# A change to a kernel

A Trainium2 kernel in raw Bass. Each change is traced through the code before it is run; then its result is given, and at the end why.

## The inputs

The reference program's inputs, by name, type and shape:

~~~text
x: float32 [4096, 128]
adj: float32 [4096, 4096]
L0_gnn_W: float32 [128, 128]
L0_gnn_b: float32 [128]
L1_gnn_W_msg: float32 [128, 128]
L1_gnn_b_msg: float32 [128]
L1_gnn_W_ih: float32 [384, 128]
L1_gnn_W_hh: float32 [384, 128]
L1_gnn_b_ih: float32 [384]
L1_gnn_b_hh: float32 [384]
L2_gnn_W_in: float32 [128, 128]
L2_gnn_W_out: float32 [128, 128]
L3_gnn_t: float32 [1]
L3_gnn_alpha: float32 [1]
L3_gnn_W: float32 [128, 128]
L3_gnn_b: float32 [128]
~~~

## The kernel

This version passes the check below. Parts that the changes do not touch are left out, as marked.

~~~python
import concourse.bass as bass
from concourse import mybir
from contextlib import ExitStack
import itertools
N = 4096
F = 128
P = 128
GC = 1024
NG = N // GC
GB = GC // P
NB = N // P
JB = 2
VU = GC // (JB * P)
NU = NB // JB
BANK = 512
CH = GC // BANK
CB = BANK // P
RAW = 7
HIGH = 6
PRODUCT_LAG = 6
EPS = 1e-5
L0, L1, L2, L2T, L3 = range(5)
LAYER = [0, 1, 2, 2, 3]
SWEEP_ORDER = ("0F 0F 0F 0S 0F 10 0S 0S 0S 0V 0S 0V 0D 1V 0V 0S 10 0D 0S 1S 0V 0V 0D 10 1S 0D 1S 10 20 1V 20 20 30 1S 30 1S 2S 1V 1S 20 1S 21 21 1V 21 2S 30 1V 30 2S 21 31 2V 31 2S 31 31 2V 2S 32 2V 3V 32 3S 32 3S 32 3S")
PARTS = ([(g, [k]) for g in range(2) for k in range(VU)] + [(2, [0, 1]), (2, [2, 3])] + [(3, [0, 1, 2, 3])])
SUMS_ON = {"S": "rows by act", "V": "rows by dve", "F": "rows by fold"}
HELD = VU
def first_summed(i):
    return i + ("%dF" % i in SWEEP_ORDER)
# ... lines 30 to 41 left out
        elif what in SUMS_ON:
# ... lines 43 to 46 left out
PASSES = [[(2, 2, [L0]), (3, 3, [L0]), (2, 3, [L0]), (1, 1, [L0]), (1, 3, [L0, L1]), (1, 2, [L0, L1]), (0, 3, [L0, L1]), (0, 2, [L0, L1]), (0, 1, [L0]), (0, 1, [L1])], [(2, 3, [L1]), (3, 2, [L1]), (0, 0, [L1]), (2, 1, [L1]), (1, 1, [L1]), (1, 0, [L1]), (2, 2, [L1]), (2, 0, [L1, L2]), (3, 0, [L1, L2]), (3, 3, [L1]), (3, 1, [L1, L2])], [(3, 1, [L2T]), (3, 0, [L2T]), (3, 2, [L2T]), (2, 0, [L2T]), (2, 1, [L2T]), (3, 3, [L2T]), (3, 2, [L2]), (3, 3, [L2]), (2, 3, [L2T]), (2, 2, [L2T]), (2, 2, [L2]), (2, 1, [L2]), (2, 3, [L2, L3]), (1, 2, [L2T]), (1, 1, [L2T]), (1, 2, [L2]), (1, 3, [L2T]), (1, 0, [L2T]), (1, 1, [L2]), (1, 2, [L3]), (1, 3, [L2]), (1, 3, [L3]), (1, 0, [L2]), (0, 3, [L2T]), (0, 0, [L2T]), (0, 1, [L2T]), (0, 2, [L2T]), (0, 1, [L2, L3]), (0, 2, [L2, L3]), (0, 3, [L2]), (0, 0, [L2]), (0, 3, [L3])], [(3, 3, [L3]), (3, 1, [L3]), (1, 1, [L3]), (1, 0, [L3]), (3, 2, [L3]), (3, 0, [L3]), (2, 2, [L3]), (0, 0, [L3]), (2, 1, [L3]), (2, 0, [L3])]]
def visits():
    out, seen = [], set()
    for g, j, products in itertools.chain(*PASSES):
        first = products != [L2T] and (g, j) not in seen
        if first:
            seen.add((g, j))
        out.append((g, j, products, "cols" if first else ""))
    return out
VISITS = visits()
SWEEP = len(sweep())
LOADS = sweep() + [(g, j, k, products, sums) for g, j, products, sums in VISITS for k in range(VU)]
UNITS = len(LOADS)
ALL = sorted((g, j, k) for g in range(NG) for j in range(NG) for k in range(VU))
for _p in (L0, L1, L2, L2T, L3):
    assert sorted((g, j, k) for g, j, k, ps, _ in LOADS if _p in ps) == ALL
for _kind in ("rows", "cols"):
    assert sorted((g, j, k) for g, j, k, _, sums in LOADS if sums.startswith(_kind)) == ALL
COLUMNS_DONE = 1 + max(unit for unit, load in enumerate(LOADS) if load[4] == "cols")
PART_OF = {(g, k): n for n, (g, ks) in enumerate(PARTS) for k in ks}
SUMMED = [[u for u in range(SWEEP) if LOADS[u][0] == g and LOADS[u][2] in ks and LOADS[u][4] in (SUMS_ON["S"], SUMS_ON["V"])]
          for g, ks in PARTS]
PART_END = [1 + max(us) for us in SUMMED]
FIRST_PART = [min(n for n, (g, _) in enumerate(PARTS) if g == i) for i in range(NG)]
LAST_PART = [max(n for n, (g, _) in enumerate(PARTS) if g == i) for i in range(NG)]
assert PART_END == sorted(PART_END)
SHARED = [[u for u in range(SWEEP) if LOADS[u][0] == g and LOADS[u][4] == "rows"] for g in range(NG)]
FOLDS = [[u for u in range(SWEEP) if LOADS[u][0] == g and LOADS[u][4] == SUMS_ON["F"]] for g in range(NG)]
SHARED_END = [1 + max(us, default=-1) for us in SHARED]
assert SHARED_END[1:] == sorted(SHARED_END[1:])
SUMS_ENDED = [{how: sum(load[4] == how for load in LOADS[:end]) for how in SUMS_ON.values()} for end in PART_END]
def slots():
    out, used, held_by = [], [-1] * (RAW + HELD), [-1] * HELD
    for unit, (g, j, k, products, sums) in enumerate(LOADS):
# ... lines 81 to 93 left out
SLOT = slots()
LOADED = [unit for unit in range(UNITS) if LOADS[unit][4] != "held"]
def landings(unit):
    return sum(SLOT[u] == SLOT[unit] for u in LOADED if u <= unit)
def last_use_before(unit):
    return max((u for u in range(unit) if SLOT[u] == SLOT[unit]), default=None)
def same_kind_before(unit):
    return sum(load[4] == LOADS[unit][4] for load in LOADS[:unit])
PASS_ENDS = [SWEEP + VU * sum(len(p) for p in PASSES[:n]) for n in range(len(PASSES) + 1)]
SAVED_AFTER = {(L1, 3, 2)}
class Run:
    def __init__(self, p, g, first):
        self.p, self.g, self.first, self.last = p, g, first, first
    @property
    def closed(self):
        return self.last + 1
def runs():
    out, open_run = [], {}
    for v, (g, j, k, products, _) in enumerate(LOADS):
# ... lines 113 to 126 left out
    before = [None, None]
# ... lines 128 to 134 left out
RUNS = runs()
HANDED_ON = {r.before: r for r in sorted(RUNS, key=lambda r: r.first)
             if r.before is not None and r.first == r.before.closed and r.before.last >= SWEEP}
OPENED_BY_CHUNK = {r.first for r in HANDED_ON.values()}
CLOSED_BY_CHUNK = {r.last for r in HANDED_ON} | {UNITS - 1}
LAST_RUN = max(RUNS, key=lambda r: r.last)
assert LAST_RUN.p == L3 and LOADS[UNITS - 1][3] == [L3] and UNITS - 1 not in OPENED_BY_CHUNK
HANDED_NO = {r: n for n, r in enumerate(sorted(HANDED_ON, key=lambda r: (r.last, HANDED_ON[r].p, r.p)) + [LAST_RUN])}
TURN_AT = {L1: 0, L3: 0}
PROJECT_AT = {L0: 2, L2: 3, L2T: 1, L3: 4}
SPLIT_WEIGHTS_AT = 19
SELF_LOW_AT = 3
MSG_LOW_AT = 3
MSG_AT = 1
GATES_AT = (3, 6)
MIX_AT = 9
TAKE_AT = 2
TAKE_LATER = {(L2, 1, False): -3, (L2T, 3, False): -1, (L3, 1, True): 1, (L1, 1, True): -1, (L0, 1, False): -1, (L3, 3, False): -3, (L3, 2, False): 2, (L0, 0, False): 1, (L2T, 1, False): 1, (L2, 3, False): 2, (L2, 0, False): -1, (L2, 0, True): 1, (L2T, 3, True): -1, (L3, 0, True): 2, (L3, 2, True): -1, (L2T, 2, True): 1, (L3, 3, True): -1, (L2T, 1, True): -1, (L1, 0, True): -1, (L1, 2, False): -2, (L3, 0, False): 1}
SCALE_AT = {L2: 6, L2T: 6, L3: 7}
HIGH_AT = {L0: 9, L1: 16, L2: 14}
ACT_NORM_AT = {L1: (16, 16), L2: (12, 13)}
ACT_MSG_AT = 3
ACT_GATES_AT = (6, 9)
ACT_NEW_AT = (7, 10)
OWN_AT = {L1: 0, L3: -5}
ADD_OWN_AT = (1, 2)
LAST_OWN_AT = (-4, -3, -1)
RESIDUAL_AT = {L0: 5, L1: 12, L2: 6, L2T: 6, L3: 7}
STATS_AT = {L0: (5, 5), L1: (12, 13), L2: (6, 6)}
NORM_AT = {L0: 7, L1: 14, L2: 9}
LOW_AT = {L0: 8, L1: 16, L2: 14}
DVE_NEW_AT = (6, 9)
DVE_MIX_AT = (7, 10)
DEGREES_AT = 25
ROW_STATS_AT = (1, 2, 2, -2)
ROW_COPY_AT = (18, 3, 2, 1)
ROW_SPREAD_AT = (0, 3, 2, 1)
ROW_BASE_AT = (3, 4, 4, 2)
PART_SUM_AT = [3, 1, 1, 0, 3, 1, 2, 0, 0, 0, 1]
PART_HIGH_AT = [0, 1, 2, 2, 5, 5, 2, 2, 2, 3, 3]
PART_LOW_AT = [2, 1, 2, 1, 1, 4, 2, 3, 3, 3, 3]
ROW_BASE = [max(PART_END[FIRST_PART[g]] - 1, SHARED_END[g] + ROW_BASE_AT[g]) for g in range(NG)]
PART_SUM = [max(PART_END[n] + PART_SUM_AT[n], ROW_BASE[g]) for n, (g, _) in enumerate(PARTS)]
for _at in ([0] * len(PARTS), PART_HIGH_AT, PART_LOW_AT):
    assert sorted(range(len(PARTS)), key=lambda n: (PART_SUM[n] + _at[n], n)) == list(range(len(PARTS)))
BIAS_AT = [SWEEP + at for at in (27, 27, 6, 12)]
# ... lines 181 to 183 left out
X_AFTER = (4, 1, 36, 38)
PARAMS_AFTER = 60
SPAN = {L0: 3, L1: 11, L2: 5, L2T: 1, L3: 1}
TAIL = 19
class Epilogue:
    def __init__(self, run, start):
        self.run, self.p, self.g, self.start = run, run.p, run.g, start
        run.epilogue = self
def epilogues():
    out, free = [], 0
    for r in sorted((r for r in RUNS if r.final), key=lambda r: (r.last, r.p)):
        out.append(Epilogue(r, max(r.closed, free)))
        free = out[-1].start + SPAN[r.p]
    return out
EPILOGUES = epilogues()
def shifts_before(k):
    return sum(NORM_OF[LAYER[e.p] + 1, e.g] < k for e in EPILOGUES if e.p in ACT_NORMED)
def before(e, products):
    return sum(x.p in products for x in EPILOGUES[:EPILOGUES.index(e)])
PROJ = (L0, L2, L2T, L3)
SELF = (L1, L3)
ACT_SCALED = (L2, L2T, L3)
ACT_NORMED = (L1, L2)
NORM = (L0, L1, L2)
NORM_OF = {}
# ... lines 209 to 211 left out
SPLIT_NO = {}
for _u in range(UNITS):
    if LOADS[_u][3]:
        SPLIT_NO[_u] = len(SPLIT_NO)
def splits_before(unit):
    return sum(u < unit for u in SPLIT_NO)
def takes(on_vector):
    out = {}
    for r in sorted(RUNS, key=lambda r: (take_unit(r), r.last, not r.final, r.p)):
        if r.has_partial == on_vector:
            out[r] = len(out)
    return out
def take_unit(r):
    start = r.epilogue.start if r.final and r.p != L1 else r.closed
    return start + TAKE_AT + TAKE_LATER.get((r.p, r.g, r.final), 0)
ACT_TAKES, DVE_TAKES = takes(False), takes(True)
W0, WMSG, WIH, WHH, WIN, WOUT, W3 = 0, 1, 2, 5, 8, 9, 10
NPAR = 11
WEIGHT = {L0: W0, L2: WIN, L2T: WOUT, L3: W3}
BR0, BR3 = 0, 1
BMSG, BIH, BHH = 0, 1, 4
NCOL = 7
def build_gnn(nc, x_in, a_rows, a_cols, params, rows, alpha, out):
    F32, F32R = mybir.dt.float32, mybir.dt.float32r
    ACT = mybir.ActivationFunctionType
    ALU = mybir.AluOpType
    AX = mybir.AxisListType
    ctx = ExitStack()
    with ctx:
        def sb(name, shape, dt=F32):
            return ctx.enter_context(nc.sbuf_tensor(name, shape, dt))
        def sem(name):
            return ctx.enter_context(nc.semaphore(name))
        with nc.sbuf_tensor("raw", [P, RAW, JB * GC], F32) as raw:
            pass
        a_low = sb("a_low", [P, RAW, JB * GC], F32R)
        a_high = sb("a_high", [P, HIGH, GC], F32R)
        x = sb("x", [P, NB, F])
        with nc.sbuf_tensor("held", [P, HELD, JB * GC], F32) as held:
            pass
        with nc.sbuf_tensor("held_low", [P, HELD, JB * GC], F32R) as held_low:
            pass
        h_high = [None, sb("h_high1", [P, NB, F], F32R)]
        h_low = [None, sb("h_low1", [P, NB, F], F32R)]
        h_high[0] = sb("h_high0", [P, NB, F], F32R)
        h_low[0] = sb("h_low0", [P, NB, F], F32R)
        partial = [sb(f"partial{i}", [P, GC]) for i in range(NG)]
        with nc.sbuf_tensor("par", [P, NPAR * P + NCOL], F32) as par:
# ... lines 260 to 265 left out
        with nc.sbuf_tensor("ybuf", [P, 2 * GC], F32) as ybuf:
# ... lines 267 to 306 left out
        acc = ctx.enter_context(nc.psum_tensor("acc", [P, 2, GC], F32))
        E = ctx.enter_context(nc.psum_tensor("E", [P, 4, BANK], F32))
        def landed_in(unit):
            slot = SLOT[unit]
            return raw[:, slot, :] if slot < RAW else held[:, slot - RAW, :]
        def low_in(unit):
            slot = SLOT[unit]
            return a_low[:, slot, :] if slot < RAW else held_low[:, slot - RAW, :]
        def bank(i):
            return E[:, i, :]
        def banks(i):
            return E[:, i:i + 2, :].rearrange("p a b -> p (a b)")
        def row_bank(g):
            return 2 * (g % 2)
        def row_sums(g):
            return bank(row_bank(g))[:, 0:GB]
        def part(n):
            g, ks = PARTS[n]
            return slice(g * GB + ks[0] * JB, g * GB + (ks[-1] + 1) * JB)
        def w(i):
            return par[:, bass.ts(i, P)]
        def gate_high(i):
            return gates_high[:, bass.ts(i - WIH, P)]
        def gate_low(i):
            return par_low[:, bass.ts(i, P)]
        def group(t, g):
            return t[:, g * GB:(g + 1) * GB, :]
        halves = [range(GB // 2), range(GB // 2, GB)]
        def pieces(e):
            if e.run is LAST_RUN:
                return [(True, range(0, CB)), (False, range(CB, GB))]
            return [(False, range(GB))]
        def blocks(flat):
            return flat.rearrange("p (b f) -> p b f", f=F)
        def partial_of(p, g):
            return partial[g - 2 if p == L2 else g]
# ... lines 343 to 348 left out
        act_half = sem("act_half")
        dve_half = sem("dve_half")
        pe_high = sem("pe_high")
        pe_half = sem("pe_half")
        first_chunk_closed = sem("first_chunk_closed")
        act_take = sem("act_take")
        dve_take = sem("dve_take")
        act_summed = sem("act_summed")
        dve_summed = sem("dve_summed")
# ... lines 358 to 393 left out
        msg_low_ready = sem("msg_low_ready")
        gate_weights = sem("gate_weights")
        projected = sem("projected")
        first_projected = sem("first_projected")
        scaled = sem("scaled")
        first_scaled = sem("first_scaled")
        biased = sem("biased")
        x_new = sem("x_new")
        first_x_new = sem("first_x_new")
        msg_done = sem("msg_done")
        msg_ready = sem("msg_ready")
        gates_done = sem("gates_done")
# ... lines 406 to 415 left out
        def wait(eng, semaphore, count):
            if count > 0:
                eng.wait_ge(semaphore, count)
        def sum_taken(eng, run, chunk=CH - 1):
            if run.has_partial:
                wait(eng, dve_take, CH * DVE_TAKES[run] + chunk + 1)
            else:
                wait(eng, act_take, CH * ACT_TAKES[run] + chunk + 1)
        def sum_closed(eng, run, chunk):
            if chunk == 0 and run in HANDED_NO:
                eng.wait_ge(first_chunk_closed, HANDED_NO[run] + 1)
            else:
                eng.wait_ge(pe_half, JB * splits_before(run.closed))
        def first_run(p, g):
            return next(r for r in RUNS if (r.p, r.g) == (p, g))
        def final_run(p, g):
            return next(r for r in RUNS if (r.p, r.g) == (p, g) and r.final)
        def partial_free(eng, r):
            if r.p == L1 and not r.has_partial:
                sum_taken(eng, final_run(L0, r.g))
            elif r.p == L2:
                wait(eng, msg_done, r.g - 2 + 1)
            elif r.p == L3 and r.g == 2:
                wait(eng, msg_done, 3)
            elif r.p == L3:
                sum_taken(eng, final_run(L2, 3 if r.g == 1 else 2))
        def workspace_free(eng, e):
            wait(eng, projected, before(e, PROJ))
            wait(eng, mix_turned, before(e, (L1,)))
        block = ctx.enter_context(nc.Block())
        @block.sync
        def _(sp):
            for n, unit in enumerate(LOADED):
# ... lines 449 to 456 left out
                if old is not None:
                    if LOADS[old][3]:
                        sp.wait_ge(pe_half, JB * (SPLIT_NO[old] + 1))
                    elif LOADS[old][4] == SUMS_ON["S"]:
                        sp.wait_ge(act_summed, same_kind_before(old) + 1)
                    else:
                        sp.wait_ge(dve_summed, same_kind_before(old) + 1)
                if SLOT[unit] >= RAW:
                    assert unit < SWEEP
                sp.dma_start(landed_in(unit), source).then_inc(landed[SLOT[unit]], 16)
                if n in X_AFTER:
                    i = X_AFTER.index(n)
                    sp.dma_start(group(x, i), group(x_in, i)).then_inc(x_loaded[i], 16)
                if n == PARAMS_AFTER:
                    sp.dma_start(par[:, :], params).then_inc(params_in, 16)
                    for r in range(2):
                        sp.dma_start(brow[:, r, :], rows[r:r + 1, :].partition_broadcast(P)).then_inc(rows_in, 16)
                    sp.dma_start(alpha_col[:, :], alpha.partition_broadcast(P)).then_inc(rows_in, 16)
            for e in EPILOGUES:
                if e.p == L3:
                    for first, blocks_of in pieces(e):
                        if first:
                            sp.wait_ge(first_x_new, 1)
                        else:
                            sp.wait_ge(x_new, before(e, PROJ) + 1)
                        mine = slice(e.g * GB + blocks_of.start, e.g * GB + blocks_of.stop)
                        sp.dma_start(out[:, mine, :], x[:, mine, :]).then_inc(stored, 16)
            sp.wait_ge(stored, 16 * sum(len(pieces(e)) for e in EPILOGUES if e.p == L3))
        @block.gpsimd
        def _(pool):
# ... lines 487 to 492 left out
            def reciprocal_std(k):
                pool.wait_ge(var_ready, k + 1)
                nc.gpsimd.tensor_tensor(rstd[:, :], veps[:, :], mhalf[:, 0:GB], ALU.pow).then_inc(rstd_ready, 1)
# ... lines 496 to 508 left out
        def _(act):
# ... lines 510 to 512 left out
            def normalize(k, g, half):
                act.wait_ge(shift_ready, shifts_before(k) + 1)
                act.wait_ge(part_done, len(PARTS))
                wait(act, h_ready, k)
                for b in halves[half]:
                    last = nc.scalar.activation(tn[:, bass.ts(b, F)], x[:, g * GB + b, :], ACT.Relu,
                                                scale=rstd[:, b:b + 1], bias=shift[:, b:b + 1])
                if half == 1:
                    last.then_inc(normed, 1)
            def high_part(k, layer, g):
                act.wait_ge(normed, k + 1)
                nc.scalar.activation(group(h_high[layer % 2], g), blocks(tn), ACT.Relu).then_inc(high_ready, 1)
# ... lines 525 to 537 left out
            def take(r):
# ... lines 539 to 544 left out
                for c in range(CH):
# ... lines 546 to 550 left out
                    else:
                        nc.scalar.copy(target[:, mine], acc[:, r.bank, mine]).then_inc(act_take, 1)
            def take_self(e):
                act.wait_ge(self_turned, before(e, SELF) + 1)
                workspace_free(act, e)
                wait(act, gates_done, CH * before(e, (L1,)))
                nc.scalar.copy(self_high[:, :], banks(2)).then_inc(selfT_high, 1)
                nc.scalar.copy(hsT, banks(2)).then_inc(selfT_ready, 1)
            def scale_projection(e):
                wait(act, x_new, before(e, PROJ))
                act.wait_ge(degrees_done, 2 if e.p == L2T else 1)
                for first, blocks_of in pieces(e):
                    if first:
                        act.wait_ge(first_projected, 1)
                    else:
                        act.wait_ge(projected, before(e, PROJ) + 1)
                    for b in blocks_of:
                        last = nc.scalar.activation(upd[:, bass.ts(b, F)], bank(b // CB)[:, bass.ts(b % CB, P)], ACT.Copy,
                                                    scale=scale[e.p][:, e.g * GB + b:e.g * GB + b + 1])
                    last.then_inc(first_scaled if first else scaled, 1)
            def message(e):
                act.wait_ge(msg_done, before(e, (L1,)) + 1)
                wait(act, projected, before(e, PROJ))
                wait(act, gates_done, CH * before(e, (L1,)))
                nc.scalar.activation(msg_high[:, :], banks(0), ACT.Relu, bias=cols[:, BMSG:BMSG + 1]).then_inc(msg_ready, 1)
                nc.scalar.activation(msgT, banks(0), ACT.Relu, bias=cols[:, BMSG:BMSG + 1]).then_inc(msg_ready, 1)
            def gates(q):
                act.wait_ge(gates_done, q + 1)
                wait(act, mixed, q)
                nc.scalar.activation(gate_r, bank(2), ACT.Sigmoid, bias=gbias[:, 0:1]).then_inc(r_ready, 1)
                nc.scalar.activation(gate_z, bank(3), ACT.Sigmoid, bias=gbias[:, 1:2]).then_inc(z_ready, 1)
            def new_state(q):
                act.wait_ge(new_sum, q + 1)
                nc.scalar.activation(new_n, new_n, ACT.Tanh, bias=cols[:, BIH + 2:BIH + 3]).then_inc(n_ready, 1)
            def epilogue(e, at):
                if at == TAKE_AT and e.p == L1:
                    take_self(e)
                if e.p in ACT_SCALED and at == SCALE_AT[e.p]:
                    scale_projection(e)
                if e.p == L1:
                    if at == ACT_MSG_AT:
                        message(e)
                    for c in range(CH):
                        q = CH * before(e, (L1,)) + c
                        if at == ACT_GATES_AT[c]:
                            gates(q)
                        if at == ACT_NEW_AT[c]:
                            new_state(q)
                if e.p in ACT_NORMED:
                    for half in range(2):
                        if at == ACT_NORM_AT[e.p][half]:
                            normalize(before(e, NORM), e.g, half)
                if e.p in NORM and at == HIGH_AT[e.p]:
                    high_part(before(e, NORM), LAYER[e.p] + 1, e.g)
# ... lines 605 to 640 left out
        def _(dve):
            done = [0]
            def step(ins):
                done[0] += 1
                ins.then_inc(small, 1)
                dve.wait_ge(small, done[0])
# ... lines 647 to 660 left out
            def normalize(k, g):
                dve.wait_ge(rstd_ready, k + 1)
                for b in range(GB):
                    last = nc.vector.tensor_scalar(tn[:, bass.ts(b, F)], x[:, g * GB + b, :], mv[:, b, 0:1],
                                                   rstd[:, b:b + 1], ALU.subtract, ALU.mult)
                last.then_inc(normed, 1)
            def mean_shift(k):
                dve.wait_ge(rstd_ready, k + 1)
                nc.vector.scalar_tensor_tensor(out=shift[:, :], in0=mv[:, :, 0], scalar=-1.0, in1=rstd[:, :],
                                               op0=ALU.mult, op1=ALU.mult).then_inc(shift_ready, 1)
            def low_part(k, layer, g):
                dve.wait_ge(high_ready, k + 1)
                nc.vector.scalar_tensor_tensor(out=group(h_low[layer % 2], g), in0=blocks(tn), scalar=0.0,
                                               in1=group(h_high[layer % 2], g).bitcast(F32),
                                               op0=ALU.max, op1=ALU.subtract).then_inc(h_ready, 1)
            def own(e):
                layer = LAYER[e.p] % 2
                dve.wait_ge(h_ready, NORM_OF[LAYER[e.p], e.g] + 1)
                wait(dve, self_turned, before(e, SELF))
                wait(dve, mixed, CH * before(e, (L1,)))
                if e.p == L3:
                    wait(dve, projected, before(e, (L0, L2, L2T)))
                nc.vector.tensor_tensor(blocks(hsT if e.p == L3 else upd), group(h_high[layer], e.g).bitcast(F32),
                                        group(h_low[layer], e.g).bitcast(F32), ALU.add).then_inc(own_ready, 1)
            def add_own(e):
                dve.wait_ge(self_turned, before(e, SELF) + 1)
                if e.run.has_partial:
                    sum_taken(dve, first_run(e.p, e.g))
                    target = partial_of(e.p, e.g)[:, :]
                else:
                    sum_taken(dve, e.run)
                    target = y
                nc.vector.scalar_tensor_tensor(out=target, in0=banks(2), scalar=one_m_a[:, 0:1], in1=target,
                                               op0=ALU.mult, op1=ALU.add).then_inc(self_added, 1)
            def take(r):
# ... lines 696 to 700 left out
                sum_taken(dve, first_run(r.p, r.g))
                if r.p == L3:
                    dve.wait_ge(self_added, before(r.epilogue, (L3,)) + 1)
                for c in range(CH):
                    sum_closed(dve, r, c)
                    mine = bass.ts(c, BANK)
                    if r.p == L3:
                        nc.vector.scalar_tensor_tensor(out=target[:, mine], in0=acc[:, r.bank, mine], scalar=alpha_col[:, 0:1],
                                                       in1=partial_of(r.p, r.g)[:, mine], op0=ALU.mult, op1=ALU.add)\
# ... lines 710 to 713 left out
            def degrees():
                dve.wait_ge(rows_in, 48)
                dve.wait_ge(params_in, 16)
                dve.wait_ge(rows_added, len(PARTS))
                a = alpha_col[:, 0:1]
                step(nc.vector.tensor_tensor(gbias[:, :], cols[:, BIH:BIH + 2], cols[:, BHH:BHH + 2], ALU.add))
# ... lines 720 to 728 left out
            def guarded_reciprocal(deg, sc):
                step(nc.vector.tensor_scalar(flag[:, 0, :], deg[:, :], 0.0, None, ALU.is_gt))
                step(nc.vector.tensor_scalar(flag[:, 1, :], flag[:, 0, :], -1.0, 1.0, ALU.mult, ALU.add))
                step(nc.vector.tensor_tensor(flag[:, 0, :], flag[:, 0, :], deg[:, :], ALU.mult))
                step(nc.vector.tensor_tensor(flag[:, 0, :], flag[:, 0, :], flag[:, 1, :], ALU.add))
                nc.vector.reciprocal(sc[:, :], flag[:, 0, :]).then_inc(degrees_done, 1)
            def split_weights():
                dve.wait_ge(gate_weights, 1)
                nc.vector.tensor_tensor(par_low[:, WIH * P:(WIH + 6) * P], par[:, WIH * P:(WIH + 6) * P],
                                        gates_high[:, :].bitcast(F32), ALU.subtract).then_inc(gate_weights, 1)
            def self_low_part(e):
                dve.wait_ge(selfT_high, before(e, (L1,)) + 1)
                dve.wait_ge(selfT_ready, before(e, (L1,)) + 1)
                wait(dve, gates_done, CH * before(e, (L1,)))
                nc.vector.tensor_tensor(self_low[:, :], hsT, self_high[:, :].bitcast(F32), ALU.subtract).then_inc(selfT_low, 1)
            def message_low_part(e):
                dve.wait_ge(msg_ready, 2 * before(e, (L1,)) + 2)
                nc.vector.tensor_tensor(msg_low, msgT, msg_high[:, :].bitcast(F32), ALU.subtract).then_inc(msg_low_ready, 1)
            def column_degrees():
                dve.wait_ge(act_half, JB * splits_before(COLUMNS_DONE))
                dve.wait_ge(degrees_done, 1)
                step(nc.vector.tensor_reduce(csum[:, :], cpart[:, :, :].rearrange("p g b -> p b g"), AX.X, ALU.add))
                guarded_reciprocal(csum, scale[L2T])
# ... lines 752 to 777 left out
            def part_steps(n, unit):
# ... lines 779 to 795 left out
                if unit == PART_SUM[n] + PART_LOW_AT[n]:
                    dve.wait_ge(part_high, n + 1)
                    nc.vector.scalar_tensor_tensor(
                        out=h_low[0][:, mine, :], in0=blocks(tn)[:, ks[0] * JB:(ks[-1] + 1) * JB, :], scalar=0.0,
                        in1=h_high[0][:, mine, :].bitcast(F32), op0=ALU.max, op1=ALU.subtract).then_inc(part_done, 1)
            def add_bias(g):
                dve.wait_ge(rows_in, 48)
                nc.vector.tensor_tensor(group(x, g), group(x, g),
                                        brow[:, BR0, :].unsqueeze(1).to_broadcast([P, GB, F]), ALU.add)\
                    .then_inc(bias_added, 1)
            def residual(e):
                v = before(e, PROJ)
                xg = group(x, e.g)
                if e.p == L0:
                    dve.wait_ge(projected, v + 1)
                elif e.run is not LAST_RUN:
                    dve.wait_ge(scaled, before(e, ACT_SCALED) + 1)
                if e.p == L0:
                    dve.wait_ge(bias_added, sum(at <= BIAS_AT[e.g] for at in BIAS_AT))
# ... lines 815 to 818 left out
                            scalar=scale[L0][:, e.g * GB + b:e.g * GB + b + 1], in1=xg[:, b, :],
                            op0=ALU.mult, op1=ALU.add)
                elif e.p == L3:
                    for n, (first, blocks_of) in enumerate(pieces(e)):
                        if first:
                            dve.wait_ge(first_scaled, 1)
                        else:
                            dve.wait_ge(scaled, before(e, ACT_SCALED) + 1)
                        mine = slice(blocks_of.start, blocks_of.stop)
                        nc.vector.tensor_tensor(blocks(upd)[:, mine, :], blocks(upd)[:, mine, :],
                                                brow[:, BR3, :].unsqueeze(1).to_broadcast([P, len(blocks_of), F]), ALU.add)\
                            .then_inc(biased, 1)
                        dve.wait_ge(biased, before(e, (L3,)) + n + 1)
                        last = nc.vector.scalar_tensor_tensor(out=xg[:, mine, :], in0=blocks(upd)[:, mine, :], scalar=0.0,
                                                              in1=xg[:, mine, :], op0=ALU.max, op1=ALU.add)
                        if first:
                            last.then_inc(first_x_new, 1)
                else:
                    last = nc.vector.tensor_tensor(xg, xg, blocks(upd), ALU.add)
                last.then_inc(x_new, 1)
                dve.wait_ge(x_new, v + 1)
            def new_state(q):
                dve.wait_ge(r_ready, q + 1)
                nc.vector.scalar_tensor_tensor(out=new_n, in0=bank(0), scalar=cols[:, BHH + 2:BHH + 3], in1=gate_r,
                                               op0=ALU.add, op1=ALU.mult).then_inc(reset_done, 1)
                dve.wait_ge(reset_done, q + 1)
                nc.vector.tensor_tensor(new_n, new_n, bank(1), ALU.add).then_inc(new_sum, 1)
            def mix(q, c):
                dve.wait_ge(n_ready, q + 1)
                nc.vector.tensor_tensor(gate_r, hsT[:, bass.ts(c, BANK)], new_n, ALU.subtract).then_inc(mixing, 1)
                dve.wait_ge(mixing, 2 * q + 1)
                nc.vector.tensor_tensor(gate_r, gate_r, gate_z, ALU.mult).then_inc(mixing, 1)
                dve.wait_ge(mixing, 2 * q + 2)
                nc.vector.tensor_tensor(hsT[:, bass.ts(c, BANK)], gate_r, new_n, ALU.add).then_inc(mixed, 1)
            def gru_residual(e):
                dve.wait_ge(mix_turned, before(e, (L1,)) + 1)
                nc.vector.tensor_tensor(group(x, e.g), group(x, e.g), blocks(banks(2)), ALU.add).then_inc(x_gru, 1)
            def epilogue(e, at):
                if e.p in SELF and at == (LAST_OWN_AT[0] if e.run is LAST_RUN else OWN_AT[e.p]):
                    own(e)
                if e.p == L3 and at == (LAST_OWN_AT[2] if e.run is LAST_RUN else ADD_OWN_AT[e.run.has_partial]):
                    add_own(e)
                if e.p in PROJ and at == RESIDUAL_AT[e.p]:
                    residual(e)
                if e.p == L1:
                    for c in range(CH):
                        q = CH * before(e, (L1,)) + c
                        if at == DVE_NEW_AT[c]:
                            new_state(q)
                        if at == DVE_MIX_AT[c]:
                            mix(q, c)
                    if at == SELF_LOW_AT:
                        self_low_part(e)
                    if at == MSG_LOW_AT:
                        message_low_part(e)
                    if at == RESIDUAL_AT[L1]:
                        gru_residual(e)
                if e.p in NORM:
                    k = before(e, NORM)
                    for half in range(2):
                        if at == STATS_AT[e.p][half]:
                            if e.p == L1:
                                dve.wait_ge(x_gru, before(e, (L1,)) + 1)
                            statistics(k, e.g, half)
                    if at == NORM_AT[e.p]:
                        if e.p in ACT_NORMED:
                            mean_shift(k)
                        else:
                            normalize(k, e.g)
                    if at == LOW_AT[e.p]:
                        low_part(k, LAYER[e.p] + 1, e.g)
# ... lines 890 to 936 left out
        def _(pe):
            pe.wait_ge(consts, 4)
            pe.wait_ge(rounded, 2)
            def fold_rows(g):
                pe.wait_ge(dve_folds, 2 * sum(len(f) for f in FOLDS[:g + 1]))
                for b in range(GB):
                    last = nc.tensor.matmul(row_sums(g)[:, b:b + 1], fold[:, bass.ts(b, P)], ones[:, 0:1],
                                            start=True, stop=True)
                last.then_inc(fold_summed, 1)
            def spread_rows(g):
                pe.wait_ge(row_copied, g)
                for b in range(GB):
                    last = nc.tensor.matmul(row_sums(g)[:, b:b + 1], rrow[:, bass.ts(b, P)], ones[0:1, 0:1],
                                            start=True, stop=True)
                last.then_inc(row_spread, 1)
            def turn_self(e):
                pe.wait_ge(rows_saved, NG)
                pe.wait_ge(own_ready, before(e, SELF) + 1)
                wait(pe, selfT_ready, before(e, (L1,)))
                wait(pe, self_added, before(e, (L3,)))
                wait(pe, z_ready, CH * before(e, (L1,)))
                wait(pe, x_gru, before(e, (L1,)))
                source = hsT if e.p == L3 else upd
                for b in range(GB):
                    last = nc.tensor.transpose(bank(2 + b // CB)[:, bass.ts(b % CB, P)], source[:, bass.ts(b, P)],
                                               ident[:, :])
                last.then_inc(self_turned, 1)
            def project(e):
                wait(pe, x_new, before(e, PROJ))
                wait(pe, new_sum, CH * before(e, (L1,)))
                pe.wait_ge(rows_saved, NG)
                if e.p == L3:
                    pe.wait_ge(self_added, before(e, (L3,)) + 1)
                for first, blocks_of in pieces(e):
                    sum_taken(pe, e.run, 0 if first else CH - 1)
                    source = hsT if e.p == L2 else y
                    for b in blocks_of:
                        last = nc.tensor.matmul(bank(b // CB)[:, bass.ts(b % CB, P)], source[:, bass.ts(b, P)],
                                                w(WEIGHT[e.p]), start=True, stop=True)
                    last.then_inc(first_projected if first else projected, 1)
            def message(e):
                sum_taken(pe, e.run)
                pe.wait_ge(x_new, before(e, PROJ))
                wait(pe, new_sum, CH * before(e, (L1,)))
                for c in range(CH):
                    last = nc.tensor.matmul(bank(c), w(WMSG), partial[e.g][:, bass.ts(c, BANK)], start=True, stop=True)
                last.then_inc(msg_done, 1)
            def gates(e, q, c):
                mine = bass.ts(c, BANK)
                n = before(e, (L1,))
                def three(target, i, high, low, start, stop):
                    nc.tensor.matmul(target, gate_high(i), high[:, mine], start=start, stop=False)
                    nc.tensor.matmul(target, gate_low(i), high[:, mine], start=False, stop=False)
                    return nc.tensor.matmul(target, gate_high(i), low[:, mine], start=False, stop=stop)
# ... lines 991 to 1003 left out
                three(bank(0), WHH + 2, self_high, self_low, True, True)
                three(bank(1), WIH + 2, msg_high, msg_low, True, True).then_inc(gates_done, 1)
            def turn_mix(e):
                pe.wait_ge(mixed, CH * (before(e, (L1,)) + 1))
                for b in range(GB):
                    last = nc.tensor.transpose(bank(2 + b // CB)[:, bass.ts(b % CB, P)], hsT[:, bass.ts(b, P)],
                                               ident[:, :])
                last.then_inc(mix_turned, 1)
            def epilogue(e, at):
                if e.p in SELF and at == (LAST_OWN_AT[1] if e.run is LAST_RUN else TURN_AT[e.p]):
                    turn_self(e)
                if e.p in PROJ and at == PROJECT_AT[e.p]:
                    project(e)
                if e.p == L1:
                    if at == MSG_AT:
                        message(e)
                    for c in range(CH):
                        if at == GATES_AT[c]:
                            gates(e, CH * before(e, (L1,)) + c, c)
                    if at == MIX_AT:
                        turn_mix(e)
            def high_by_chunk(unit, mine):
                g, j, k, _, _ = LOADS[unit]
                s = SPLIT_NO[unit]
                pe.wait_ge(act_half, JB * s + JB)
                for r in sorted(mine, key=lambda r: HANDED_NO.get(r.before, -1) if r.first == unit else -1):
                    for c in range(CH):
# ... lines 1031 to 1084 left out
            def low_by_half(unit, mine):
                g, j, k, _, sums = LOADS[unit]
                s = SPLIT_NO[unit]
                for jb in range(JB):
                    b = j * GB + k * JB + jb
                    pe.wait_ge(dve_half, JB * s + jb + 1)
                    if sums == "rows":
                        last_of_row = unit == SHARED[g][-1] and jb == JB - 1
# ... lines 1093 to 1100 left out
                                                    h_high[LAYER[r.p] % 2][:, b, :], low_in(unit)[:, jb * GC + c * BANK:jb * GC + (c + 1) * BANK],
                                                    start=False, stop=unit == r.last and jb == JB - 1)
                    last.then_inc(pe_half, 1)
            def multiply(unit):
                g, j, k, products, _ = LOADS[unit]
                mine = [r for r in RUNS if r.p in products and r.g == g and r.first <= unit <= r.last]
                for r in mine:
                    if r.p == L0 and (k == 0 or unit < SWEEP):
                        pe.wait_ge(part_done, (PART_OF[j, k] if unit < SWEEP else LAST_PART[j]) + 1)
                    elif r.p != L0 and k == 0:
                        pe.wait_ge(h_ready, NORM_OF[LAYER[r.p], j] + 1)
                    if unit == r.first and r.before is not None and r.before not in HANDED_NO:
                        sum_taken(pe, r.before)
                if unit in OPENED_BY_CHUNK:
                    high_by_chunk(unit, mine)
                else:
                    high_by_half(unit, mine)
                if unit in CLOSED_BY_CHUNK:
                    low_by_chunk(unit, mine)
                else:
                    low_by_half(unit, mine)
            for unit in range(UNITS + TAIL):
# ... lines 1123 to 1128 left out
                    pe.wait_ge(params_in, 16)
                for e in EPILOGUES:
                    epilogue(e, unit - e.start)
                if unit in SPLIT_NO:
                    multiply(unit)
def kernel(**inputs):
    import numpy as np
    import concourse.bacc as bacc
    from concourse.bass_utils import run_bass_kernel_spmd
    def tiles(a):
        return np.ascontiguousarray(
            a.reshape(NU, JB, P, NG, GC).transpose(3, 0, 2, 1, 4).reshape(NG * NU, P, JB * GC))
    a = {k: np.asarray(v) for k, v in inputs.items()}
    params = np.concatenate([
        a["L0_gnn_W"].T, a["L1_gnn_W_msg"].T, a["L1_gnn_W_ih"].T, a["L1_gnn_W_hh"].T, a["L2_gnn_W_in"],
        a["L2_gnn_W_out"], a["L3_gnn_W"].T, a["L1_gnn_b_msg"][:, None], a["L1_gnn_b_ih"].reshape(3, F).T,
        a["L1_gnn_b_hh"].reshape(3, F).T], axis=1)
    arrays = {
        "x_in": np.ascontiguousarray(a["x"].reshape(NB, P, F).transpose(1, 0, 2)), "a_rows": tiles(a["adj"].T), "a_cols": tiles(a["adj"]),
        "params": np.ascontiguousarray(params), "rows": np.stack([a["L0_gnn_b"], a["L3_gnn_b"]]),
        "alpha": a["L3_gnn_alpha"].reshape(1, 1),
    }
    nc = bacc.Bacc("TRN2", target_bir_lowering=False, num_devices=1, dynamic_dma_scratch_size=1024)
    f32 = mybir.dt.float32
    aps = {k: nc.dram_tensor(k, v.shape, f32, kind="ExternalInput").ap() for k, v in arrays.items()}
    out = nc.dram_tensor("out", (P, NB, F), f32, kind="ExternalOutput").ap()
    build_gnn(nc, out=out, **aps)
    r = run_bass_kernel_spmd(nc, [arrays], core_ids=[0])
    return np.ascontiguousarray(r.results[0]["out"].transpose(1, 0, 2)).reshape(N, F)
~~~

## The check

Each version is built for the chip and then run in the instruction-level simulator with its race detector on. The run must end, and the outputs must be finite and agree with the reference within bounds. A version can fail by a data race, a semaphore race, a deadlock, NaN or inf, wrong values, a read of memory that it has not written, or a refusal by the build. The simulator fills memory that was never written with NaN and refuses most reads of bytes that still belong to an earlier tile.

## Change 1, to the kernel above

~~~diff
--- before.py
+++ after.py
@@ -136,10 +136,11 @@
 HANDED_ON = {r.before: r for r in sorted(RUNS, key=lambda r: r.first)
              if r.before is not None and r.first == r.before.closed and r.before.last >= SWEEP}
 OPENED_BY_CHUNK = {r.first for r in HANDED_ON.values()}
-CLOSED_BY_CHUNK = {r.last for r in HANDED_ON} | {UNITS - 1}
+CLOSED_BY_CHUNK = {r.last for r in HANDED_ON}
 LAST_RUN = max(RUNS, key=lambda r: r.last)
-assert LAST_RUN.p == L3 and LOADS[UNITS - 1][3] == [L3] and UNITS - 1 not in OPENED_BY_CHUNK
-HANDED_NO = {r: n for n, r in enumerate(sorted(HANDED_ON, key=lambda r: (r.last, HANDED_ON[r].p, r.p)) + [LAST_RUN])}
+assert LAST_RUN.p == L3 and LOADS[UNITS - 1][3] == [L3]
+assert LAST_RUN.first < UNITS - 1 and UNITS - 1 not in OPENED_BY_CHUNK
+HANDED_NO = {r: n for n, r in enumerate(sorted(HANDED_ON, key=lambda r: (r.last, HANDED_ON[r].p, r.p)))}
 TURN_AT = {L1: 0, L3: 0}
 PROJECT_AT = {L0: 2, L2: 3, L2T: 1, L3: 4}
 SPLIT_WEIGHTS_AT = 19
@@ -332,10 +333,11 @@
         def group(t, g):
             return t[:, g * GB:(g + 1) * GB, :]
         halves = [range(GB // 2), range(GB // 2, GB)]
+        chunks = [range(c * CB, (c + 1) * CB) for c in range(CH)]
         def pieces(e):
             if e.run is LAST_RUN:
-                return [(True, range(0, CB)), (False, range(CB, GB))]
-            return [(False, range(GB))]
+                return [range(0, CB), range(CB, CB + CB // 2), range(CB + CB // 2, GB)]
+            return [range(GB)]
         def blocks(flat):
             return flat.rearrange("p (b f) -> p b f", f=F)
         def partial_of(p, g):
@@ -351,6 +353,7 @@
         pe_high = sem("pe_high")
         pe_half = sem("pe_half")
         first_chunk_closed = sem("first_chunk_closed")
+        last_closed = sem("last_closed")
         act_take = sem("act_take")
         dve_take = sem("dve_take")
         act_summed = sem("act_summed")
@@ -394,12 +397,9 @@
         msg_low_ready = sem("msg_low_ready")
         gate_weights = sem("gate_weights")
         projected = sem("projected")
-        first_projected = sem("first_projected")
         scaled = sem("scaled")
-        first_scaled = sem("first_scaled")
         biased = sem("biased")
         x_new = sem("x_new")
-        first_x_new = sem("first_x_new")
         msg_done = sem("msg_done")
         msg_ready = sem("msg_ready")
         gates_done = sem("gates_done")
@@ -474,11 +474,8 @@
                     sp.dma_start(alpha_col[:, :], alpha.partition_broadcast(P)).then_inc(rows_in, 16)
             for e in EPILOGUES:
                 if e.p == L3:
-                    for first, blocks_of in pieces(e):
-                        if first:
-                            sp.wait_ge(first_x_new, 1)
-                        else:
-                            sp.wait_ge(x_new, before(e, PROJ) + 1)
+                    for n, blocks_of in enumerate(pieces(e)):
+                        sp.wait_ge(x_new, before(e, PROJ) + n + 1)
                         mine = slice(e.g * GB + blocks_of.start, e.g * GB + blocks_of.stop)
                         sp.dma_start(out[:, mine, :], x[:, mine, :]).then_inc(stored, 16)
             sp.wait_ge(stored, 16 * sum(len(pieces(e)) for e in EPILOGUES if e.p == L3))
@@ -559,15 +556,12 @@
             def scale_projection(e):
                 wait(act, x_new, before(e, PROJ))
                 act.wait_ge(degrees_done, 2 if e.p == L2T else 1)
-                for first, blocks_of in pieces(e):
-                    if first:
-                        act.wait_ge(first_projected, 1)
-                    else:
-                        act.wait_ge(projected, before(e, PROJ) + 1)
+                for n, blocks_of in enumerate(pieces(e)):
+                    act.wait_ge(projected, before(e, PROJ) + n + 1)
                     for b in blocks_of:
                         last = nc.scalar.activation(upd[:, bass.ts(b, F)], bank(b // CB)[:, bass.ts(b % CB, P)], ACT.Copy,
                                                     scale=scale[e.p][:, e.g * GB + b:e.g * GB + b + 1])
-                    last.then_inc(first_scaled if first else scaled, 1)
+                    last.then_inc(scaled, 1)
             def message(e):
                 act.wait_ge(msg_done, before(e, (L1,)) + 1)
                 wait(act, projected, before(e, PROJ))
@@ -701,9 +695,12 @@
                 sum_taken(dve, first_run(r.p, r.g))
                 if r.p == L3:
                     dve.wait_ge(self_added, before(r.epilogue, (L3,)) + 1)
-                for c in range(CH):
-                    sum_closed(dve, r, c)
-                    mine = bass.ts(c, BANK)
+                for n, blocks_of in enumerate(pieces(r.epilogue) if r is LAST_RUN else chunks):
+                    if r is LAST_RUN:
+                        dve.wait_ge(last_closed, n + 1)
+                    else:
+                        sum_closed(dve, r, n)
+                    mine = slice(blocks_of.start * P, blocks_of.stop * P)
                     if r.p == L3:
                         nc.vector.scalar_tensor_tensor(out=target[:, mine], in0=acc[:, r.bank, mine], scalar=alpha_col[:, 0:1],
                                                        in1=partial_of(r.p, r.g)[:, mine], op0=ALU.mult, op1=ALU.add)\
@@ -819,11 +816,8 @@
                             scalar=scale[L0][:, e.g * GB + b:e.g * GB + b + 1], in1=xg[:, b, :],
                             op0=ALU.mult, op1=ALU.add)
                 elif e.p == L3:
-                    for n, (first, blocks_of) in enumerate(pieces(e)):
-                        if first:
-                            dve.wait_ge(first_scaled, 1)
-                        else:
-                            dve.wait_ge(scaled, before(e, ACT_SCALED) + 1)
+                    for n, blocks_of in enumerate(pieces(e)):
+                        dve.wait_ge(scaled, before(e, ACT_SCALED) + n + 1)
                         mine = slice(blocks_of.start, blocks_of.stop)
                         nc.vector.tensor_tensor(blocks(upd)[:, mine, :], blocks(upd)[:, mine, :],
                                                 brow[:, BR3, :].unsqueeze(1).to_broadcast([P, len(blocks_of), F]), ALU.add)\
@@ -831,12 +825,12 @@
                         dve.wait_ge(biased, before(e, (L3,)) + n + 1)
                         last = nc.vector.scalar_tensor_tensor(out=xg[:, mine, :], in0=blocks(upd)[:, mine, :], scalar=0.0,
                                                               in1=xg[:, mine, :], op0=ALU.max, op1=ALU.add)
-                        if first:
-                            last.then_inc(first_x_new, 1)
+                        if n + 1 < len(pieces(e)):
+                            last.then_inc(x_new, 1)
                 else:
                     last = nc.vector.tensor_tensor(xg, xg, blocks(upd), ALU.add)
                 last.then_inc(x_new, 1)
-                dve.wait_ge(x_new, v + 1)
+                dve.wait_ge(x_new, v + len(pieces(e)))
             def new_state(q):
                 dve.wait_ge(r_ready, q + 1)
                 nc.vector.scalar_tensor_tensor(out=new_n, in0=bank(0), scalar=cols[:, BHH + 2:BHH + 3], in1=gate_r,
@@ -961,19 +955,21 @@
                     last = nc.tensor.transpose(bank(2 + b // CB)[:, bass.ts(b % CB, P)], source[:, bass.ts(b, P)],
                                                ident[:, :])
                 last.then_inc(self_turned, 1)
-            def project(e):
+            def project(e, some=None):
                 wait(pe, x_new, before(e, PROJ))
                 wait(pe, new_sum, CH * before(e, (L1,)))
                 pe.wait_ge(rows_saved, NG)
                 if e.p == L3:
                     pe.wait_ge(self_added, before(e, (L3,)) + 1)
-                for first, blocks_of in pieces(e):
-                    sum_taken(pe, e.run, 0 if first else CH - 1)
+                for n, blocks_of in enumerate(pieces(e)):
+                    if some is not None and n not in some:
+                        continue
+                    sum_taken(pe, e.run, n if e.run is LAST_RUN else CH - 1)
                     source = hsT if e.p == L2 else y
                     for b in blocks_of:
                         last = nc.tensor.matmul(bank(b // CB)[:, bass.ts(b % CB, P)], source[:, bass.ts(b, P)],
                                                 w(WEIGHT[e.p]), start=True, stop=True)
-                    last.then_inc(first_projected if first else projected, 1)
+                    last.then_inc(projected, 1)
             def message(e):
                 sum_taken(pe, e.run)
                 pe.wait_ge(x_new, before(e, PROJ))
@@ -1013,7 +1009,7 @@
                 if e.p in SELF and at == (LAST_OWN_AT[1] if e.run is LAST_RUN else TURN_AT[e.p]):
                     turn_self(e)
                 if e.p in PROJ and at == PROJECT_AT[e.p]:
-                    project(e)
+                    project(e, None if e.run is not LAST_RUN else (1, 2))
                 if e.p == L1:
                     if at == MSG_AT:
                         message(e)
@@ -1101,6 +1097,29 @@
                                                     h_high[LAYER[r.p] % 2][:, b, :], low_in(unit)[:, jb * GC + c * BANK:jb * GC + (c + 1) * BANK],
                                                     start=False, stop=unit == r.last and jb == JB - 1)
                     last.then_inc(pe_half, 1)
+            def close_last():
+                r = LAST_RUN
+                for c in range(CH):
+                    for unit in (UNITS - 1,):
+                        g, j, k, _, _ = LOADS[unit]
+                        s = SPLIT_NO[unit]
+                        pe.wait_ge(act_half, JB * s + JB)
+                        for jb in range(JB):
+                            for part in (h_high[LAYER[r.p] % 2], h_low[LAYER[r.p] % 2]):
+                                nc.tensor.matmul(acc[:, r.bank, bass.ts(c, BANK)], part[:, j * GB + k * JB + jb, :],
+                                                 a_high[:, (JB * s + jb) % HIGH, bass.ts(c, BANK)], start=False, stop=False)
+                        pe.wait_ge(dve_half, JB * s + JB)
+                        closes = unit == UNITS - 1
+                        if c == 1:
+                            project(r.epilogue, (0,))
+                        for mine in ([b for b in pieces(r.epilogue) if b.start // CB == c] if closes else [chunks[c]]):
+                            for jb in range(JB):
+                                last = nc.tensor.matmul(acc[:, r.bank, mine.start * P:mine.stop * P],
+                                                        h_high[LAYER[r.p] % 2][:, j * GB + k * JB + jb, :],
+                                                        low_in(unit)[:, jb * GC + mine.start * P:jb * GC + mine.stop * P],
+                                                        start=False, stop=mine.stop % CB == 0 and jb == JB - 1)
+                            if closes:
+                                last.then_inc(last_closed, 1)
             def multiply(unit):
                 g, j, k, products, _ = LOADS[unit]
                 mine = [r for r in RUNS if r.p in products and r.g == g and r.first <= unit <= r.last]
@@ -1129,7 +1148,9 @@
                     pe.wait_ge(params_in, 16)
                 for e in EPILOGUES:
                     epilogue(e, unit - e.start)
-                if unit in SPLIT_NO:
+                if unit == UNITS - 1:
+                    close_last()
+                elif unit in SPLIT_NO:
                     multiply(unit)
 def kernel(**inputs):
     import numpy as np
~~~

### Trace

1. Hunks in order.
- `CLOSED_BY_CHUNK` and `HANDED_NO` lose the last unit and `LAST_RUN`; a second assert is added.
- `chunks` is added; `pieces` for `LAST_RUN` becomes blocks 0-3, 4-5 and 6-7.
- Semaphore `last_closed` is added; `first_projected`, `first_scaled` and `first_x_new` go.
- `sync`: stores wait on `x_new` +n+1.
- ACT `scale_projection`: waits `projected` +n+1, increments `scaled`.
- DVE `take`: by pieces for `LAST_RUN`, on `last_closed`.
- DVE `residual`: waits `scaled` +n+1, increments `x_new` per piece.
- PE `project`: gains `some`; at `PROJECT_AT` the last run does pieces 1 and 2.
- PE `close_last`: new, replaces `multiply(UNITS - 1)`; touches `acc`, `a_high`, `low_in`, E bank 0.

2. Removed signals. Does any wait still need `pe_half` or `pe_high` from the last unit, which `close_last` never increments? `sp` waits for `pe_half` only for a slot's older user `old`, and no load follows the last. `sum_closed` uses `pe_half` for other runs, up to `splits_before(run.closed)`. `LOADS[UNITS - 1][3] == [L3]`, so only a run of L3 for that group can be open there, and that is `LAST_RUN`, which DVE now meets through `last_closed`. The renumbered `HANDED_NO` drops its final entry only, so the earlier numbers hold. No printed wait is left without its increment. The insides of `low_by_chunk` are left out.

3. Waits that `multiply` made for the last unit. The h_ready wait is taken when `k == 0`; the last unit has k = 3 if its visit's four units run in order, and the same visit's k = 0 unit waited. `LAST_RUN.first < UNITS - 1` makes the opening `sum_taken(pe, r.before)` unnecessary, and makes `start=False` right. `close_last` keeps `act_half` at JB*s+2 and `dve_half` at JB*s+2, later than the per-half waits but sufficient.

4. Products in `close_last`. For c = 0: jb 0 and 1, each with h_high and h_low against `a_high[:, (JB*s+jb) % 6, 0:512]`, then h_high against `low_in(unit)[:, jb*1024 + 0 : +512]`. For c = 1: high products over columns 512:1024, then two low pieces, columns 512:768 and 768:1024, two matmuls each. Every column receives 2 × 3 products, the high-high, low-high and high-low terms. Widths are 512 and 256 columns, each within one PSUM bank; the operands are F32R buffers. The loop name `part` is local and shadows the helper only there. Values are complete.

5. Could `project(r.epilogue, (0,))`, issued by PE inside unit UNITS-1, wait for ever? It waits `x_new` for earlier projections, `self_added`, and the first take. The last pass ends with (0,0), (2,1), (2,0), four units each, so group 0's L3 run closes at UNITS-8. If its epilogue starts there, its projection is at UNITS-4, scaling and residual at UNITS-1, all before or independent of this PE point. `LAST_OWN_AT` puts own, turn and add at start-4, -3, -1, so with start UNITS the turn is on PE at UNITS-3 and the add on DVE at UNITS-1. The take is at UNITS + 2 - 1 on DVE, from `(L3, 2, True): -1`. It needs `last_closed` 1, which PE increments in c = 0 before the projection. DVE then emits take 1 of the run while PE is waiting. No cycle appears in the printed lines; DVE loop lines are left out.

6. Counts. `sum_taken(pe, LAST_RUN, n)` asks for 2*DVE_TAKES+1, +2, +3. `LAST_RUN` takes last, if it has a partial (its L3 work begins already in the third pass), so the third increment is not confused with another run. `projected` gets three increments from PE, the waits ask +1, +2, +3. `scaled` the same from ACT. `x_new`: pieces 0 and 1 increment inside the loop, piece 2 by the common `last.then_inc(x_new, 1)`, and DVE waits v+3. `sp` waits v+1, v+2, v+3 and `stored` counts 3 pieces. Each of these has one incrementing engine. The counts agree.

7. SBUF. ACT writes upd blocks 4-5 while DVE works on blocks 0-3: disjoint. y pieces 0:512, 512:768, 768:1024 are each written by DVE before PE reads them through `sum_taken`. Block ranges of `x` stored by `sp` are finished before each store. These are ordered.

8. PSUM of `acc`. `acc` is `[P, 2, GC]` F32; one `r.bank` is 4 KiB, so columns 0:512 are one 2 KiB bank and 512:1024 the next. Piece 0 is read by DVE while PE writes c = 1: different banks, sound. Now piece 1: PE issues two low matmuls to columns 512:768, the second with `last.then_inc(last_closed, 1)`, then goes at once to piece 2 in columns 768:1024. DVE passes `dve.wait_ge(last_closed, n + 1)` with n = 1, count 2, and reads `acc[:, r.bank, 512:768]`. What holds PE back from the two piece-2 matmuls until that read ends? Between them in `close_last` there is no wait at all; the only waits precede the piece loop. Nor does DVE wait for count 3 before its piece-1 read. So a PE write and a DVE read of the same bank, all four quadrants, are unordered. The Trainium skill's PSUM page states that TensorE writing while VectorE reads one bank × quadrant collides even at disjoint columns, and that the hardware does not arbitrate.

9. How close in time? By the time piece 1's second matmul completes, piece 2's are already queued behind it with no wait to satisfy, unless DVE is still in its piece-0 take. DVE did that take before PE passed `project(..., (0,))`, because `sum_taken` for chunk 0 gates it. DVE is therefore parked at count 2 when piece 1 closes, and the overlap is likely.

10. E bank 1. In `project(e, (1, 2))`, piece 1 writes blocks 4-5 in `bank(1)` and increments `projected`; ACT may then read `bank(1)[:, 0:256]`. PE's piece 2 waits only for DVE's take of piece 2, then writes columns 256:512 of the same `bank(1)`. No line makes PE wait for ACT's read of piece 1. This is a second pair, PE write against ACT read, in one bank. The old two-piece split put each piece in its own bank.

11. Piece 1 is also read with `stop=False` as its last flag, since 6 % 4 is not 0. The Trainium skill says a synchronised read of a partial sum in mid-group is allowed, and the columns hold all their products, so values alone are not at fault here.

12. Weighing. Counts, values and progress close. Two same-bank pairs remain unordered, first `acc` piece 1 against the piece-2 matmuls, then E bank 1. The bytes are disjoint, so the failure depends on the check treating banks as the unit, which its race class names. A data race by PSUM bank conflict is forecast, met first at the piece-1 take.

Verdict before the run: it fails with a data race (chance of passing: 30 in 100).

### Result

The version failed with a data race.

~~~text
PsumBankConflict: PSUM bank conflict (core 0): DVE READ(acc) and the earlier PE WRITE(acc) both use PSUM bank 1, partitions 0-31, and nothing orders them: the earlier instruction is PE instruction #4502 and engine DVE is only synchronized with PE instructions through #4500.
Prior Instruction I-11687 :  PE Matmult out=[dt.float32@acc_set+768:[[2048, 128], [1, 256]]] in=[dt.float32r@a_low_set+5888:[[14336, 128], [1, 256]], dt.float32r@h_high1_set+896:[[4096, 128], [1, 128]]] start_tensor_calc=False stop_tensor_calc=True tile_size=(128, 128) tile_position=(0, 0)  update:S[last_closed]++1
Current Instruction I-5747 : DVE TensorScalarPtr wait:S[last_closed]>=2 out=[dt.float32@ybuf_set+512:[[2048, 128], [1, 256]]] in=[dt.float32@acc_set+512:[[2048, 128], [1, 256]], dt.float32@alpha_col_set:[[1, 128], [1, 1]], dt.float32@partial2_set+512:[[1024, 128], [1, 256]]] op0=AluOpType.mult reverse0=False op1=AluOpType.add reverse1=False apply_transpose=False is_tensor_scalar_addr=False is_scalar_tensor_tensor=True is_tensor_tensor_scan=False negate_second_output=False  update:S[dve_take]++1
~~~

## Trying a fix

Step 8 found it: PE #4502, the second piece-2 matmul (`acc` +768, `last_closed` 3), against DVE's piece-1 take (`acc` +512, `last_closed` >= 2), synchronized only through #4500, in PSUM bank 1. Step 10's E `bank(1)` pair is the same slip; both need PE waits.

~~~diff
--- before.py
+++ after.py
@@ -966,4 +966,6 @@
                         continue
                     sum_taken(pe, e.run, n if e.run is LAST_RUN else CH - 1)
+                    if blocks_of.start % CB:
+                        pe.wait_ge(scaled, before(e, ACT_SCALED) + n)
                     source = hsT if e.p == L2 else y
                     for b in blocks_of:
@@ -1114,4 +1116,6 @@
                             project(r.epilogue, (0,))
                         for mine in ([b for b in pieces(r.epilogue) if b.start // CB == c] if closes else [chunks[c]]):
+                            if mine.start % CB:
+                                sum_taken(pe, r, 1)
                             for jb in range(JB):
                                 last = nc.tensor.matmul(acc[:, r.bank, mine.start * P:mine.stop * P],
~~~

PE now waits for take 1 before the piece-2 low matmuls, and for ACT's scaling of piece 1 before projecting piece 2. Take 1 needs only `last_closed` 2, and that scaling only the second `projected` increment, both issued earlier by PE, so no cycle appears. The counts fit the three pieces. What remains is the read of an accumulation group still open at `stop=False`, or a fault in left-out lines; a pass is likelier. Chance of passing: 85 in 100.

The patched version stopped with an error in the simulator.

~~~text
RuntimeError: Attempt to read from psum tensor acc but that data is in the middle of an accumulation group. 
~~~

### A second try, on top of the first

The run shows that the first try ordered the same-bank accesses but fell short: the conflict is gone, and a fault it hid now shows. The message says that a read of `acc` met data in the middle of an accumulation group. Piece 1 ends at block 6, so `stop=mine.stop % CB == 0 and jb == JB - 1` is false for both its low matmuls, yet its second one raises `last_closed` to 2, on which DVE takes columns 512:768. Step 11 saw the flag but counted it harmless. The repair must close each bank before any piece of it is read. One low product over all 512 columns, stopping at `jb == JB - 1`, closes every column. `last_closed` then counts banks: pieces 0, 1 and 2 wait for 1, 2 and 2. Take, projection, scaling and store stay in three pieces.

~~~diff
--- before.py
+++ after.py
@@ -698,5 +698,5 @@
                 for n, blocks_of in enumerate(pieces(r.epilogue) if r is LAST_RUN else chunks):
                     if r is LAST_RUN:
-                        dve.wait_ge(last_closed, n + 1)
+                        dve.wait_ge(last_closed, blocks_of.start // CB + 1)
                     else:
                         sum_closed(dve, r, n)
@@ -1115,7 +1115,5 @@
                         if c == 1:
                             project(r.epilogue, (0,))
-                        for mine in ([b for b in pieces(r.epilogue) if b.start // CB == c] if closes else [chunks[c]]):
-                            if mine.start % CB:
-                                sum_taken(pe, r, 1)
+                        for mine in [chunks[c]]:
                             for jb in range(JB):
                                 last = nc.tensor.matmul(acc[:, r.bank, mine.start * P:mine.stop * P],
~~~

Both banks of `acc` are now complete and stopped over their full width before DVE reads them, and PE writes neither afterwards, so the extra PE wait in `close_last` can go. `last_closed` reaches 2, matching waits of 1, 2 and 2. The `scaled` wait still keeps piece 2's projection off `bank(1)` while ACT reads it, and ACT needs only the second `projected` increment. The remaining risk is a later count or a left-out line. Chance of passing: 89 in 100.

The patched version passed the check.

The run confirms the whole-bank closing and the two `last_closed` increments; the patched version was not run on a chip. It cures both same-bank pairs, but DVE's piece-1 take no longer precedes piece 2's low matmuls. The `scaled` wait was not tested alone, and the first try's run stopped at `acc`, so "ordered the same-bank accesses" is shown there at most. "The repair must close each bank" is more than the runs show: the message objects only to the data that is read, and setting `stop` on piece 1's second low matmul, with the first try's waits kept, was not tried. The chip allows a synchronised mid-group read.

## Why change 1 failed

What decides is the Trainium skill's PSUM rule: a TensorE write and a VectorE read of one bank and quadrant collide even at disjoint columns, without arbitration, and colliding reads mostly return wrong data. A chip would be harmed too where the accesses overlap (not run for this kernel). Before the change each take read a whole `BANK` chunk that PE had closed. The second fault is the simulator's: it refuses a read inside an open accumulation group.

The trace in hindsight. The forecast was right. Step 8 decided it and holds, as does its count of two piece-2 matmuls with no wait before them. Step 12 says that the check's race class names banks; the printed check names only a data race, and it is the message that names the bank.

Step 6's "if it has a partial" is settled: the message shows DVE reading `partial2_set` and updating `dve_take`. Step 5's doubt is settled by the last run, which ended, though the DVE loop lines stay left out.

Step 10's pair follows from the code but was never reported: the first message came before it, and the patched version adds the `scaled` wait. Step 11 is right that values were not at fault, and the chip allows such a read when it is synchronised; it did not foresee that the simulator refuses one with `stop=False`.

To carry over. When a hand-over between TensorE and a PSUM reader is cut into pieces smaller than a 2 KiB bank, check what keeps the producer from writing the rest of that bank while the first piece is read. Disjoint columns do not separate them; different quadrants do. Check also that the simulator sees the accumulation group stopped over the columns that are read.
